# A change to a kernel

A Trainium2 kernel in raw Bass for eight cores. Each change is traced through the code before it is run; then its result is given, and at the end why.

## The inputs

From the reference program:

~~~python
kernel_name = 'mk_prb_d1_jaxref_2048_e792ce'
def setup_inputs(seed: int = 0):
    np.random.seed(seed)
    _w = jnp.asarray
    def _L0_attn_setup():
        import jax, jax.numpy as jnp
        import numpy as np
        BSZ, T, D, N, R = (2, 2048, 2048, 16, 128)
        key = jax.random.key(seed)
        ks = jax.random.split(key, 5)
        x = jax.random.normal(ks[0], (BSZ, T, D), dtype=jnp.float32)
        W_xproj = jax.random.normal(ks[1], (R + 2 * N, D), dtype=jnp.float32) * 0.02
        W_dt = jax.random.normal(ks[2], (D, R), dtype=jnp.float32) * 0.02
        b_dt = jnp.exp(jax.random.uniform(ks[3], (D,), minval=np.log(0.001), maxval=np.log(0.1)).astype(jnp.float32))
        A_log = jax.random.normal(ks[4], (D, N), dtype=jnp.float32) * 0.01
        D_param = jnp.ones((D,), dtype=jnp.float32)
        return {'x': x, 'W_xproj': W_xproj, 'W_dt': W_dt, 'b_dt': b_dt, 'A_log': A_log, 'D_param': D_param}
    _L0_attn_in = _L0_attn_setup()
    def _L0_ffn_setup():
        import jax, jax.numpy as jnp
        import numpy as np
        @jax.custom_vjp
        def ste_sign(x):
            return jnp.sign(x)
        def _ste_fwd(x):
            return (jnp.sign(x), None)
        def _ste_bwd(_, g):
            return (g,)
        ste_sign.defvjp(_ste_fwd, _ste_bwd)
        D_MODEL = 2048
        D_HIDDEN = 8192
        key = jax.random.key(seed)
        k_x, k_up, k_dn = jax.random.split(key, 3)
        x = jax.random.normal(k_x, (2, 2048, D_MODEL), dtype=jnp.float32)
        up_weight = jax.random.normal(k_up, (D_HIDDEN, D_MODEL), dtype=jnp.float32) * 0.02
        down_weight = jax.random.normal(k_dn, (D_MODEL, D_HIDDEN), dtype=jnp.float32) * 0.02
        up_scale = jnp.ones((D_HIDDEN,), dtype=jnp.float32)
        down_scale = jnp.ones((D_MODEL,), dtype=jnp.float32)
        output_scale = jnp.ones((1,), dtype=jnp.float32)
        return {'x': x, 'up_weight': up_weight, 'down_weight': down_weight, 'up_scale': up_scale, 'down_scale': down_scale, 'output_scale': output_scale}
    _L0_ffn_in = _L0_ffn_setup()
    _d = {
        "L0_attn_x": _L0_attn_in["x"],
        "L0_attn_W_xproj": _L0_attn_in["W_xproj"],
        "L0_attn_W_dt": _L0_attn_in["W_dt"],
        "L0_attn_b_dt": _L0_attn_in["b_dt"],
        "L0_attn_A_log": _L0_attn_in["A_log"],
        "L0_attn_D_param": _L0_attn_in["D_param"],
        "L0_ffn_up_weight": _L0_ffn_in["up_weight"],
        "L0_ffn_down_weight": _L0_ffn_in["down_weight"],
        "L0_ffn_up_scale": _L0_ffn_in["up_scale"],
        "L0_ffn_down_scale": _L0_ffn_in["down_scale"],
        "L0_ffn_output_scale": _L0_ffn_in["output_scale"],
    }
    _x0 = _d["L0_attn_x"]
    _d["L0_attn_x"] = jax.random.normal(jax.random.fold_in(jax.random.key(seed), 1), (16, 2048, 2048), dtype=_x0.dtype)
    del _x0
    return _d
~~~

## The kernel

This version passes the check below. Parts that the changes do not touch are left out, as marked.

~~~python
import numpy as np
import ml_dtypes
from contextlib import ExitStack
import concourse.bass as bass
import concourse.mybir as mybir
from concourse.bass_utils import run_bass_kernel_spmd
F32 = mybir.dt.float32
BF16 = mybir.dt.bfloat16
FP8 = mybir.dt.float8e4
AF = mybir.ActivationFunctionType
ALU = mybir.AluOpType
AX = mybir.AxisListType
B_CORE = 2
T = 2048
D = 2048
N = 16
HID = 8192
TT = 512
NT = (B_CORE * T) // TT
SEQ = T // TT
NDC = D // 128
NJ = HID // 128
UPT = NJ + 64
STEPS = NT * NDC
NPOS = STEPS * N
NP = NPOS // 2
PPS = N // 2
NU = NT * UPT
LB = 3
NFB = 3
NWR = 4
NLD = 3
GAP0 = 2.45
SA = NDC + 4
GAP = (NPOS + 12 - UPT * GAP0) / (NU - UPT)
H_LO = -60
H_HI = 2 * NPOS + 160
def unit_pos(m):
    return GAP0 * min(m, UPT) + GAP * max(m - UPT, 0)
def half(pos):
    return max(H_LO, int(np.floor(2 * pos + 1e-6)))
def by_half(positions):
    out = {}
    for i, pos in enumerate(positions):
        out.setdefault(half(pos), []).append(i)
    return out
def is_up(m):
    return m % UPT < NJ
def is_last_down(m):
    return m % UPT >= NJ and (m % UPT - NJ) % 4 == 3
def f_step(m):
    return (m // UPT) * NDC + (m % UPT - NJ) // 4
def bank_uses():
    out, n = [], -1
    for m in range(NU):
        if is_up(m) or (m % UPT - NJ) % 4 == 0:
            n += 1
        out.append(n)
    return out
def f_positions():
    out, pos = [], -100
    for m in range(NU):
        if is_last_down(m):
            pos = max(unit_pos(m) + 6, pos + 3)
            out.append(pos)
    return out
def ln_spots(k):
    return [256 * (k - 1) + 96 + 16 * a + b for a in range(8) for b in (7, 11)]
def plan_loads():
    jobs = []
    for k in range(1, NT):
        for i in range(8):
            jobs.append((256 * (k - 1) + 30 + 6 * i, "stat", k, i))
        for j in range(8):
            jobs.append((ln_spots(k)[2 * j] - 2, "norm", k, j))
    for m in range(UPT):
        for hf in range(2):
            jobs.append((unit_pos(m) - 1, "sign", m, hf))
    jobs.sort(key=lambda j: j[0])
    free = [-1000] * NLD + [-1000] * 3 + [-190] * 4 + [unit_pos(NJ) + 1] * 4
    until = ([1e9] * NLD + [unit_pos(4 * q - 2) for q in (5, 6, 7)]
             + [unit_pos(4 * q - 2) for q in (12, 13, 14, 15)] + [unit_pos(UPT) - 8] * 4)
    turns = [0] * len(free)
    rows = []
    for pos, kind, a, b in jobs:
        e = min((e for e in range(len(free)) if pos < until[e]), key=lambda e: free[e])
        rows.append((kind, a, b, e, turns[e], free[e] + 1, pos))
        turns[e] += 1
        free[e] = pos
    return rows, turns
def carries(k):
    return k % SEQ != SEQ - 1
def carried_steps(s):
    k = s // NDC
    return NDC * (k - k // SEQ - 1) + s % NDC + 1
def in_bank(P):
    return P < SA * PPS and P % PPS in (2, 3, 4)
def st_no(P):
    k = P // 128
    n = 128 * (k - k // SEQ) + P % 128 + 1
    return n - sum(in_bank(i) for i in range(min(P + 1, SA * PPS)))
def first_no(s, n):
    q = carried_steps(s)
    before = (q - 1) + (q - 1 + NDC - 1) // NDC
    return before + 1 + (n >= N // 2 and s % NDC == 0)
def build_nc():
    nc = bass.Bass("TRN2", target_bir_lowering=False, dynamic_dma_scratch_size=4096)
    def dram(name, shape, dt, kind):
        return nc.dram_tensor(name, shape, dt, kind=kind).ap()
# ... lines 110 to 114 left out
    dpar_d = dram("dpar", [128, NDC], F32, "ExternalInput")
    usc_d = dram("usc", [128, NJ], F32, "ExternalInput")
    dsc_d = dram("dsc", [128, NDC], F32, "ExternalInput")
    osc_d = dram("osc", [128, 1], F32, "ExternalInput")
    w_d = dram("w", [UPT, 128, 2048], F32, "ExternalInput")
    idb_d = dram("identb", [128, 128], BF16, "ExternalInput")
    cv_d = dram("cvals", [128, 5], F32, "ExternalInput")
    xt_d = dram("xt", [D, B_CORE * T], F32, "ExternalInput")
    out_d = dram("out", [D, B_CORE * T], F32, "ExternalOutput")
    scr_w = dram("scr_w", [UPT, 128, 2048], FP8, "Internal")
    scr_x = dram("scr_x", [NT, 4, 128, NDC * 128], BF16, "Internal")
    scr_y = dram("scr_y", [D, B_CORE * T], F32, "Internal")
    scr_bc = dram("scr_bc", [NT, 32 * TT], BF16, "Internal")
    stk = ExitStack()
    def sb(name, shape, dt):
        return stk.enter_context(nc.sbuf_tensor(name, shape, dt))
    def pst(name, shape, dt):
        return stk.enter_context(nc.psum_tensor(name, shape, dt))
    def sem(name):
        return stk.enter_context(nc.semaphore(name))
    with stk:
        xn = sb("xn", [128, NDC * TT], BF16)
        xs = sb("xs", [128, NDC * 128], BF16)
        bct = sb("bct", [128, 32 * TT], BF16)
        hid = sb("hid", [128, NJ * TT], BF16)
        w_t = sb("w_t", [128, 2 * 2048], F32)
        acc = sb("acc", [128, 2 * 2048], F32)
# ... lines 142 to 144 left out
        xc = sb("xc", [128, 2 * TT], BF16)
        ld = sb("ld", [128, NLD * 1024], F32)
        xnt = sb("xnt", [128, 2 * 512], BF16)
        xq = sb("xq", [128, 3 * TT], F32)
# ... lines 149 to 159 left out
        dpar_sb = sb("dpar_sb", [128, NDC], F32)
        usc_sb = sb("usc_sb", [128, NJ], F32)
        dsos = sb("dsos", [128, NDC], F32)
        osc_sb = sb("osc_sb", [128, 1], F32)
        cv_sb = sb("cv_sb", [128, 5], F32)
# ... lines 165 to 171 left out
        hidf = hid[:, :].bitcast(F32)
        xnf = xn[:, :].bitcast(F32)
        wx_f, wdt_f = hidf[:, 0:2560], hidf[:, 2560:4608]
        xn_v = xn[:, :].rearrange("p (s c t) -> p s c t", s=4, c=NDC)
        bc0 = zf[0:32, 0:256].bitcast(BF16)
        rows, turns = plan_loads()
        NPL = len(turns)
        place = ([ld[:, i * 1024:(i + 1) * 1024] for i in range(NLD)]
                 + [hidf[:, q * 1024:(q + 1) * 1024] for q in (5, 6, 7, 12, 13, 14, 15)]
                 + [xnf[:, q * 1024:(q + 1) * 1024] for q in range(4)])
        loads_at = by_half([r[5] for r in rows])
        uses_at = by_half([r[6] for r in rows])
        units_at = by_half([unit_pos(m) for m in range(NU)])
        evac_at = by_half([unit_pos(m) + 2.9 for m in range(NU)])
        turn = bank_uses()
        f_pos = f_positions()
        o_add_at = by_half(f_pos)
        y_load_at = by_half([max(p - 8, 16 * s + 34) for s, p in enumerate(f_pos)])
        o_store_at = by_half([p + 2 for p in f_pos])
        w_store_at = by_half([unit_pos(m) + 0.6 for m in range(UPT)])
        w_load_at = by_half([unit_pos(m + UPT - NWR) + 2.1 for m in range(NU - UPT)])
        xn_load_at = by_half([max(unit_pos((k - 1) * UPT + NJ) + 1, 256 * (k - 1) + 224)
                              if k > 1 else unit_pos(UPT) - 7 for k in range(1, NT)])
        s_x0 = [sem(f"s_x0{i}") for i in range(4)]
        s_cst = sem("s_cst")
        s_ld = [sem(f"s_ld{i}") for i in range(NPL)]
        s_wl = [sem(f"s_wl{i}") for i in range(NWR)]
        s_ws = [sem(f"s_ws{i}") for i in range(NWR)]
        s_xss, s_bs, s_xn = sem("s_xss"), sem("s_bs"), sem("s_xn")
        s_xc = [sem("s_xc0"), sem("s_xc1")]
        s_bct = [sem(f"s_bct{i}") for i in range(6)]
        s_xt = [sem("s_xt0"), sem("s_xt1"), sem("s_xt2")]
        s_ys = [sem("s_ys0"), sem("s_ys1"), sem("s_ys2")]
        s_os = [sem("s_os0"), sem("s_os1")]
        s_zf = [sem("s_zf0"), sem("s_zf1")]
        s_dpair = [sem("s_dpair0"), sem("s_dpair1")]
        s_dadd = [None, sem("s_dadd1"), sem("s_dadd2")]
        s_xT, s_prj, s_dmm, s_mm = sem("s_xT"), sem("s_prj"), sem("s_dmm"), sem("s_mm")
        s_junk, s_xnt, s_dr0 = sem("s_junk"), sem("s_xnt"), sem("s_dr0")
# ... lines 211 to 217 left out
        s_scan, s_w, s_prod = sem("s_scan"), sem("s_w"), sem("s_prod")
# ... lines 219 to 221 left out
        s_wcast, s_lnsum, s_lnvar, s_lnnmr = (sem("s_wcast"), sem("s_lnsum"), sem("s_lnvar"),
                                              sem("s_lnnmr"))
        s_u, s_Bu, s_padd, s_fold = sem("s_u"), sem("s_Bu"), sem("s_padd"), sem("s_fold")
        s_y1, s_y = sem("s_y1"), sem("s_y")
        def x0(ts):
            return hidf[:, 8192 + ts * 2048:8192 + (ts + 1) * 2048]
        def wslot(m):
            return wr[:, (m % NWR) * 2048:(m % NWR + 1) * 2048]
        def dslot(s):
            return delta[:, (s % 2) * TT:(s % 2 + 1) * TT]
        def xslot(s):
            return xc[:, (s % 2) * TT:(s % 2 + 1) * TT]
        def uslot(s):
            return u_t[:, (s % 2) * TT:(s % 2 + 1) * TT]
        def tslot(s):
            return xq[:, (s % 3) * TT:(s % 3 + 1) * TT]
        def zslot(s):
            return zf[:, (s % 2) * TT:(s % 2 + 1) * TT]
        def aslot(s):
            return acc[:, (s % 2) * 2048:(s % 2 + 1) * 2048]
        def gslot(s, i):
            return w_t[:, ((3 * s + i) % 2) * 2048:((3 * s + i) % 2 + 1) * 2048]
        def pair_bank(P):
            return ps_h[:, (P % 2) * 1024:(P % 2 + 1) * 1024]
        def by_state(t):
            return t.rearrange("p (n t) -> p n t", n=2)
        def rows_of(t, s):
            k, c = divmod(s, NDC)
            return t[c * 128:(c + 1) * 128, k * TT:(k + 1) * TT]
        def blocks(t):
            return t.rearrange("p (b c) -> p b c", b=4)
        def group_free(G):
            s, i = divmod(G, 3)
            if s < SA:
                return s_padd, 3 * s + 2 * i - 1
            return s_dadd[i], 16 * (s - SA + 1)
        def used(row):
            kind, a, i = row[:3]
            if kind == "stat":
                return s_junk, 8 + 16 * (a - 1) + 2 * i + 2
            if kind == "norm":
                return s_xnt, 16 * a + 2 * i + 2
            return s_sg, 2 * a + i + 1
        def last_used(e):
            return used([r for r in rows if r[3] == e][-1])
        before = {(r[3], r[4] + 1): used(r) for r in rows}
# ... lines 268 to 273 left out
        def tensor_program():
# ... lines 275 to 300 left out
            for h in range(H_LO, H_HI):
# ... lines 302 to 337 left out
                for m in units_at.get(h, ()):
# ... lines 339 to 341 left out
                    else:
                        pe.wait_ge(s_wl[m % NWR], 16 * ((m - UPT) // NWR + 1))
                    q = (j - NJ) % 4
                    if j < NJ or q == 0:
# ... lines 346 to 353 left out
                    if j == 0 and k:
                        pe.wait_ge(s_xn, 64 * k)
                    if NJ <= j < NJ + 4:
                        pe.wait_ge(s_relu, NJ * k + 16 * q + 16)
                    b = turn[m] % NFB
                    for i in range(16):
# ... lines 360 to 366 left out
        def scalar_program():
# ... lines 368 to 377 left out
            def mean_square(k):
                act.wait_ge(s_lnsum, k + 1)
                act.mul(ln[:, 24:28], ln[:, 20:24], -1.0 / D).then_inc(s_lnm, 1)
                act.mul(ln[:, 28:32], ln[:, 16:20], 1.0 / D).then_inc(s_lnm, 1)
                act.wait_ge(s_lnm, 2 * k + 2)
                act.activation(ln[:, 32:36], ln[:, 24:28], AF.Square).then_inc(s_lnm2, 1)
            def rstd(k):
                act.wait_ge(s_lnvar, k + 1)
                act.activation(ln[:, 40:44], ln[:, 36:40], AF.Ln,
                               bias=cv_sb[:, 0:1]).then_inc(s_lnl, 1)
                act.wait_ge(s_lnl, k + 1)
                act.activation(ln[:, 44:48], ln[:, 40:44], AF.Exp,
                               scale=cv_sb[:, 1:2]).then_inc(s_lnrstd, 1)
# ... lines 391 to 404 left out
            for i in range(16):
# ... lines 406 to 410 left out
                               scale=ln[:, 44 + ts:45 + ts],
                               bias=ln[:, 48 + ts:49 + ts]).then_inc(s_xnt, 1)
                if i == 1:
                    act.activation(negA[:, :], negA[:, :], AF.Exp).then_inc(s_negA, 1)
                    act.wait_ge(s_negA, 1)
                    act.mul(negA[:, :], negA[:, :], cv_sb[:, 2:3]).then_inc(s_negA, 1)
                    act.mul(dsos[:, :], dsos[:, :], osc_sb[:, 0:1]).then_inc(s_ds, 1)
                    act.wait_ge(s_negA, 2)
                    act.wait_ge(s_ds, 1)
            act.wait_ge(s_prj, 2)
            act.copy(dr[:, 0:TT], ps_f[:, 0:512]).then_inc(s_dr0, 1)
            for h in range(H_LO, H_HI):
                s, o = divmod(h + 33, 32)
                if o == 0 and 0 <= s < STEPS:
                    c = s % NDC
                    act.wait_ge(s_dmm, s + 1)
                    if s >= 2:
                        act.wait_ge(s_u, s - 1)
                        act.wait_ge(s_dA, 3 * PPS * (s - 1))
                    act.activation(dslot(s), ps_m[:, :], AF.Exp,
                                   bias=bdt_sb[:, c:c + 1]).then_inc(s_sp, 1)
                    act.wait_ge(s_sp, s + 1)
                    act.activation(dslot(s), dslot(s), AF.Ln, bias=1.0).then_inc(s_delta, 1)
                    if s // NDC % SEQ:
                        act.wait_ge(s_delta, s + 1)
# ... lines 436 to 438 left out
                k, o = h // 512 + 1, h % 512 - 192
                if 1 <= k < NT and o == -32:
                    mean_square(k)
                if 1 <= k < NT and o == -24:
                    rstd(k)
                if 1 <= k < NT and 0 <= o < 256 and o % 32 in (18, 26):
                    i = o // 32 * 2 + (o % 32 == 26)
                    ts, g = divmod(i, 4)
                    act.wait_ge(s_xT, 16 * k + i + 1)
                    if g == 0 and (k > 1 or ts):
                        act.wait_ge(s_xss, 16 * (4 * k + ts))
                        act.wait_ge(s_prj, 2 + 4 * (k - 1) + ts)
                    act.copy(xs[:, g * 512:(g + 1) * 512], ps_tr[:, 0:512]).then_inc(s_xs, 1)
                if 1 <= k < NT and 0 <= o < 256 and o % 64 == 61:
                    ts = o // 64
                    act.wait_ge(s_prj, 2 + 4 * (k - 1) + ts + 1)
                    if ts == 0 and k > 1:
                        act.wait_ge(s_dmm, NDC * (k - 1))
                    if k > 1 or ts:
                        act.wait_ge(s_bs, 16 * (1 + 4 * (k - 1) + ts))
                    at = (k % 2) * TT + ts * 128
                    act.copy(dr[:, at:at + 128], ps_m[:, 0:128]).then_inc(s_drbc, 1)
                    act.copy(bc[:, :], ps_m[0:32, 128:256]).then_inc(s_drbc, 1)
                for r in uses_at.get(h, ()):
# ... lines 463 to 474 left out
                    elif kind == "norm":
# ... lines 476 to 479 left out
                        for e in range(2):
                            if i:
                                act.wait_ge(s_xT, 16 * a + 2 * i + e - 1)
                            act.activation(xnt[:, e * 512:(e + 1) * 512],
                                           buf[:, e * 512:(e + 1) * 512], AF.Identity,
                                           scale=ln[:, 44 + ts:45 + ts],
                                           bias=ln[:, 48 + ts:49 + ts]).then_inc(s_xnt, 1)
                    else:
                        if i == 0 and a >= NWR:
                            act.wait_ge(s_mm, a - NWR + 1)
# ... lines 490 to 492 left out
                for back, half in ((14, 0), (-2, 1)):
                    s, o = divmod(h + back, 32)
                    if o == 0 and 0 <= s < STEPS and s // NDC % SEQ:
                        k, c = divmod(s, NDC)
                        if half and c:
                            continue
                        lo, hi = (half * N // 2, (half + 1) * N // 2) if c == 0 else (0, N)
                        act.wait_ge(s_u, s + 1)
                        if c == 0:
# ... lines 502 to 516 left out
                if o == 0 and 0 <= P < NP:
                    s, j = divmod(P, PPS)
                    if j == 0:
                        act.wait_ge(s_delta, s + 1)
                    for e in range(2):
                        col = 2 * P % (NDC * N) + e
                        act.activation(pair_bank(P)[:, e * TT + 1:(e + 1) * TT],
                                       dslot(s)[:, 1:TT], AF.Exp,
                                       scale=negA[:, col:col + 1]).then_inc(s_dA, 1)
                    act.copy(by_state(pair_bank(P))[:, :, 0], cv_sb[:, 3:5]).then_inc(s_dA, 1)
                    if s // NDC % SEQ:
                        k, c = divmod(s, NDC)
                        if j in (0, 4):
                            act.wait_ge(s_first, first_no(s, 2 * j))
                        f = (s % 2) * N + 2 * j
                        act.copy(by_state(Bu[:, P % LB * 1024:(P % LB + 1) * 1024])[:, :, 0],
                                 dA0[:, f:f + 2]).then_inc(s_put, 1)
                s, o = divmod(h - 1, 32)
                if o == 0 and 0 <= s < STEPS:
                    c = s % NDC
                    act.wait_ge(s_sp, min(s + 2, STEPS))
                    act.wait_ge(s_xc[s % 2], 16 * (s // 2 + 1))
                    act.activation(ps_m[:, :], xslot(s), AF.Identity,
                                   scale=dpar_sb[:, c:c + 1]).then_inc(s_dx, 1)
                for m in evac_at.get(h, ()):
                    j = m % UPT
                    b = turn[m] % NFB
                    if is_up(m):
                        act.wait_ge(s_mm, m + 1)
                        if m == 0:
# ... lines 547 to 549 left out
                        if m in (20, 24, 28):
                            act.wait_ge(*last_used(m // 4 - 2))
                        if m in (48, 52, 56, 60):
                            act.wait_ge(*last_used(m // 4 - 6))
                        act.activation(hid[:, j * TT:(j + 1) * TT],
                                       ps_f[:, b * 512:(b + 1) * 512], AF.Relu,
                                       scale=usc_sb[:, j:j + 1]).then_inc(s_relu, 1)
        def vector_program():
# ... lines 558 to 565 left out
            for i in range(16):
                ts, g = divmod(i, 4)
                dve.wait_ge(s_xT, i + 1)
                dve.tensor_copy(xn[:, ts * 2048 + g * 512:ts * 2048 + (g + 1) * 512],
                                ps_trs[i % 2][:, 0:512]).then_inc(s_ev0, 1)
            dve.wait_ge(s_prj, 1)
            dve.tensor_copy(bc0, ps_f[0:32, 512:1024]).then_inc(s_bc0, 1)
            for h in range(H_LO, H_HI):
                P, o = divmod(h, 4)
                if o == 0 and 0 <= P < NP:
                    s, j = divmod(P, PPS)
                    k, c = divmod(s, NDC)
                    b = P % LB
                    dve.wait_ge(s_dA, 3 * P + 3)
                    dve.wait_ge(s_Bu, P + 1)
                    if k % SEQ:
                        dve.wait_ge(s_put, PPS * (carried_steps(s) - 1) + j + 1)
                    bank = pair_bank(P)
                    dve.tensor_tensor_scan(bank, bank, Bu[:, b * 1024:(b + 1) * 1024], 0.0,
                                           ALU.mult, ALU.add).then_inc(s_scan, 1)
                    half = aslot(s)[:, j % 2 * 1024:(j % 2 + 1) * 1024]
                    if j < 2:
                        to = half
                        if j == 0 and s >= 2:
                            dve.wait_ge(s_y, s - 1)
                    elif in_bank(P):
                        to = bank
                    else:
                        i = j // 2 - 1
                        to = gslot(s, i)[:, j % 2 * 1024:(j % 2 + 1) * 1024]
                        if s < SA:
                            if j == 5 and s:
                                dve.wait_ge(*group_free(3 * s - 1))
                        elif (3 * s + i - 2) % 3 == 0 and 3 * s + i - 2 >= 3 * SA:
                            dve.wait_ge(s_dpair[j % 2], 16 * (s - SA + 1))
                        elif j % 2 == 0:
                            dve.wait_ge(*group_free(3 * s + i - 2))
                    if c == 0 and j in (0, 1, 4):
                        if k == 0:
                            dve.wait_ge(s_bct[{0: 1, 1: 3, 4: 5}[j]], 16)
                        elif j != 1:
                            dve.wait_ge(s_bct[{0: 1, 4: 3}[j]], 16 * (k + 1))
                    dve.wait_ge(s_scan, P + 1)
                    of_c = bct[:, (16 + 2 * j) * TT:(18 + 2 * j) * TT]
                    if in_bank(P):
                        col = 2 * P % (NDC * N)
                        n = 3 * s + j - 1
                        dve.tensor_copy(st[:, col:col + 2],
                                        by_state(bank)[:, :, TT - 1]).then_inc(s_st0, 1)
                        dve.wait_ge(s_st0, n)
                        dve.tensor_tensor(to, bank, of_c, ALU.mult).then_inc(s_prod, 1)
                        dve.wait_ge(s_prod, n)
                        dve.wait_ge(s_w, P - 1)
                        dve.tensor_tensor(half, bank, half, ALU.add).then_inc(s_w, 1)
                    else:
                        dve.tensor_tensor(to, bank, of_c, ALU.mult).then_inc(s_w, 1)
                for s in o_add_at.get(h, ()):
                    c = s % NDC
                    m = s // NDC * UPT + NJ + 4 * c + 3
                    b = turn[m] % NFB
                    dve.wait_ge(s_mm, m + 1)
                    dve.wait_ge(s_zf[s % 2], 16 * (s // 2 + 1))
                    if s == 0:
                        dve.wait_ge(s_ds, 1)
                    dve.scalar_tensor_tensor(zslot(s), ps_f[:, b * 512:(b + 1) * 512],
                                             dsos[:, c:c + 1], zslot(s),
                                             ALU.mult, ALU.add).then_inc(s_oadd, 1)
                s, o = divmod(h - 6, 32)
                if o == 0 and 0 <= s < STEPS:
                    dve.wait_ge(s_dx, s + 1)
                    dve.wait_ge(s_xt[s % 3], 16 * (s // 3 + 1))
                    dve.tensor_tensor(tslot(s), ps_m[:, :], tslot(s), ALU.add).then_inc(s_t, 1)
        def gpsimd_program():
            pool = nc.gpsimd
            def sums(k):
                pool.wait_ge(s_junk, 8 + 16 * k)
                if k == 0:
                    pool.wait_ge(s_sum0, 8)
                a = ln[:, 0:16].rearrange("p (c h) -> p c h", h=2)
                pool.tensor_tensor(ln[:, 16:24], a[:, :, 0], a[:, :, 1],
                                   ALU.add).then_inc(s_lnsum, 1)
            def variance(k):
                pool.wait_ge(s_lnm2, k + 1)
                pool.tensor_tensor(ln[:, 36:40], ln[:, 28:32], ln[:, 32:36],
                                   ALU.subtract).then_inc(s_lnvar, 1)
            def shift(k):
                pool.wait_ge(s_lnrstd, k + 1)
                pool.tensor_tensor(ln[:, 48:52], ln[:, 24:28], ln[:, 44:48],
                                   ALU.mult).then_inc(s_lnnmr, 1)
# ... lines 655 to 660 left out
            for h in range(H_LO, H_HI):
                k, o = h // 512 + 1, h % 512
                if 1 <= k < NT and o == 156:
                    sums(k)
                if 1 <= k < NT and o == 164:
                    variance(k)
                if 1 <= k < NT and o == 172:
                    shift(k)
                s, o = divmod(h + 17, 32)
                if o == 0 and 0 <= s < STEPS:
                    pool.wait_ge(s_delta, s + 1)
                    pool.wait_ge(s_xc[s % 2], 16 * (s // 2 + 1))
                    if s >= 2:
                        pool.wait_ge(s_Bu, PPS * (s - 1))
                        if (s - 2) // NDC % SEQ:
                            pool.wait_ge(s_q0, first_no(s - 2, N - 1))
                    pool.tensor_tensor(uslot(s), dslot(s), xslot(s), ALU.mult).then_inc(s_u, 1)
                    if s // NDC % SEQ:
# ... lines 679 to 681 left out
                        pool.wait_ge(s_dA0, q)
                        pool.wait_ge(s_st, st_no(PPS * (s - NDC) + 7))
                        if s < NDC + SA:
                            pool.wait_ge(s_st0, 3 * (s - NDC) + 3)
                        pool.tensor_tensor(d0, d0, st[:, c * N:(c + 1) * N],
                                           ALU.mult).then_inc(s_cp, 1)
                for back, half in ((11, 0), (-5, 1)):
                    s, o = divmod(h + back, 32)
                    if o == 0 and 0 <= s < STEPS and s // NDC % SEQ:
                        k, c = divmod(s, NDC)
                        if half and c:
                            continue
                        lo, hi = (half * N // 2, (half + 1) * N // 2) if c == 0 else (0, N)
                        b = (s % 2) * N
                        pool.wait_ge(s_cp, carried_steps(s))
# ... lines 697 to 700 left out
                if o == 0 and 0 <= P < NP:
                    s, j = divmod(P, PPS)
                    k, c = divmod(s, NDC)
                    if j == 0:
                        pool.wait_ge(s_u, s + 1)
                    if c == 0 and j in (0, 1, 4):
                        if k == 0:
                            pool.wait_ge(s_bct[{0: 0, 1: 2, 4: 4}[j]], 16)
                        elif j != 1:
                            pool.wait_ge(s_bct[{0: 0, 4: 2}[j]], 16 * (k + 1))
                    if P >= LB:
                        pool.wait_ge(s_scan, P - LB + 1)
                    b = P % LB
                    t0 = 1 if k % SEQ else 0
                    pool.tensor_tensor(
                        by_state(Bu[:, b * 1024:(b + 1) * 1024])[:, :, t0:TT],
                        uslot(s)[:, t0:TT].unsqueeze(1).to_broadcast([128, 2, TT - t0]),
                        by_state(bct[:, 2 * j * TT:(2 * j + 2) * TT])[:, :, t0:TT],
                        ALU.mult).then_inc(s_Bu, 1)
                P, o = divmod(h - 1, 4)
                s, j = divmod(P, PPS)
                if o == 0 and 0 <= s < SA and j >= 5:
                    half = aslot(s)[:, j % 2 * 1024:(j % 2 + 1) * 1024]
                    pool.wait_ge(s_w, P + 1)
                    if j == 7:
                        pool.wait_ge(s_padd, 3 * s + 1)
                    pool.tensor_tensor(half, half,
                                       gslot(s, j // 2 - 1)[:, j % 2 * 1024:(j % 2 + 1) * 1024],
                                       ALU.add).then_inc(s_padd, 1)
                for at, e in ((9, 0), (13, 1)):
                    s, o = divmod(h - at, 32)
                    if o == 0 and SA <= s < STEPS:
                        pool.wait_ge(s_w, 8 * s + 3 + e)
                        pool.dma_start(aslot(s)[:, e * 1024:(e + 1) * 1024],
                                       gslot(s, 0)[:, e * 1024:(e + 1) * 1024],
                                       accum_op=ALU.add).then_inc(s_dpair[e], 16)
                s, o = divmod(h - 25, 32)
                if o == 0 and SA <= s < STEPS:
                    pool.wait_ge(s_w, 8 * s + 6)
                    for e in range(2):
                        pool.wait_ge(s_dpair[e], 16 * (s - SA + 1))
                    pool.dma_start(aslot(s), gslot(s, 1), accum_op=ALU.add).then_inc(s_dadd[1], 16)
                s, o = divmod(h - 37, 32)
                if o == 0 and SA <= s < STEPS:
                    pool.wait_ge(s_w, 8 * s + 8)
                    pool.wait_ge(s_dadd[1], 16 * (s - SA + 1))
                    pool.dma_start(aslot(s), gslot(s, 2), accum_op=ALU.add).then_inc(s_dadd[2], 16)
                s, o = divmod(h - 49, 32)
                if o == 0 and 0 <= s < STEPS:
                    a = aslot(s)
                    if s < SA:
                        pool.wait_ge(s_padd, 3 * s + 3)
                    else:
                        pool.wait_ge(s_dadd[2], 16 * (s - SA + 1))
                    pool.tensor_tensor(a[:, 0:1024], a[:, 0:1024], a[:, 1024:2048],
                                       ALU.add).then_inc(s_fold, 1)
                s, o = divmod(h - 53, 32)
                if o == 0 and 0 <= s < STEPS:
                    pool.wait_ge(s_fold, s + 1)
                    pool.wait_ge(s_t, s + 1)
                    pool.tensor_tensor(tslot(s), tslot(s), aslot(s)[:, 0:TT],
                                       ALU.add).then_inc(s_y1, 1)
                s, o = divmod(h - 57, 32)
                if o == 0 and 0 <= s < STEPS:
                    pool.wait_ge(s_y1, s + 1)
                    pool.tensor_tensor(tslot(s), tslot(s), aslot(s)[:, TT:2 * TT],
                                       ALU.add).then_inc(s_y, 1)
        def sync_program():
            sp = nc.sync
            for ts in range(4):
                sp.dma_start(x0(ts), x_d[ts * 128:(ts + 1) * 128, :]).then_inc(s_x0[ts], 16)
            def load_row(r):
                kind, a, i, e, t = rows[r][:5]
                if t:
                    sp.wait_ge(*before[e, t])
                elif e >= NLD + 7:
                    sp.wait_ge(s_mm, NJ)
                elif e >= NLD + 3:
                    sp.wait_ge(s_xnt, 16)
                    sp.wait_ge(s_sum0, 8)
                if kind == "sign":
                    of = w_d[a, :, i * 1024:(i + 1) * 1024]
                else:
                    row = a * TT + (i // 2) * 128
                    of = x_d[row:row + 128, (i % 2) * 1024:(i % 2 + 1) * 1024]
# ... lines 786 to 789 left out
            for ts in range(4):
                sp.wait_ge(s_ev0, 4 * ts + 4)
                sp.dma_start(scr_x[0, ts], xn[:, ts * 2048:(ts + 1) * 2048]).then_inc(s_xss, 16)
            sp.wait_ge(s_bc0, 1)
            sp.dma_start(scr_bc[0].rearrange("(r t) -> r t", r=32), bc0).then_inc(s_bs, 16)
            def load_bct(k, lo, hi, i):
                sp.dma_start(bct[:, lo * TT:hi * TT],
                             scr_bc[k, lo * TT:hi * TT].partition_broadcast(128)
                             ).then_inc(s_bct[i], 16)
            for h in range(H_LO, H_HI):
# ... lines 800 to 802 left out
                s, o = divmod(h + 34, 32)
                if o == 0 and 0 <= s < STEPS:
                    k, c = divmod(s, NDC)
                    if c == 0:
                        sp.wait_ge(s_xss, 64 * (k + 1))
                    if s >= 2:
                        sp.wait_ge(s_dx, s - 1)
                        sp.wait_ge(s_u, s - 1)
                    sp.dma_start(blocks(xslot(s)),
                                 scr_x[k, :, :, c * 128:(c + 1) * 128].rearrange(
                                     "b p t -> p b t")).then_inc(s_xc[s % 2], 16)
                if h == -48:
# ... lines 815 to 819 left out
                o = h - 512 * k
                if 1 <= k < NT and o == -30:
                    sp.wait_ge(s_bs, 16 * (1 + 4 * k))
                    sp.wait_ge(s_Bu, 128 * k - 4)
                    if (k - 1) % SEQ:
                        sp.wait_ge(s_q0, first_no(NDC * k - 1, N - 1))
                    load_bct(k, 0, 8, 0)
                if 1 <= k < NT and o == -17:
                    sp.wait_ge(s_w, 128 * k - 4)
                    load_bct(k, 16, 24, 1)
                if 1 <= k < NT and o == -13:
                    sp.wait_ge(s_Bu, 128 * k)
                    load_bct(k, 8, 16, 2)
                if 1 <= k < NT and o == 0:
                    sp.wait_ge(s_w, 128 * k)
                    load_bct(k, 24, 32, 3)
                for m in w_store_at.get(h, ()):
                    sp.wait_ge(s_sg, 2 * m + 2)
                    sp.dma_start(scr_w[m], wslot(m)).then_inc(s_ws[m % NWR], 16)
                k, o = h // 512 + 1, h % 512 - 192
                if 1 <= k < NT and 0 <= o < 256 and o % 64 == 58:
                    ts = o // 64
                    sp.wait_ge(s_xs, 16 * (k - 1) + 4 * ts + 4)
                    sp.dma_start(scr_x[k, ts], xs[:, :]).then_inc(s_xss, 16)
                if 1 <= k < NT and 0 <= o < 256 and o % 64 == 62:
                    ts = o // 64
                    sp.wait_ge(s_drbc, 8 * (k - 1) + 2 * ts + 2)
                    sp.dma_start(scr_bc[k].rearrange("(r t) -> r t", r=32)[
                        :, ts * 128:(ts + 1) * 128], bc[:, :]).then_inc(s_bs, 16)
                for i in xn_load_at.get(h, ()):
                    k = i + 1
                    sp.wait_ge(s_mm, (k - 1) * UPT + NJ)
                    sp.wait_ge(s_xss, 64 * (k + 1))
                    if k == 1:
                        for e in range(NLD + 7, NLD + 11):
                            if turns[e]:
                                sp.wait_ge(*last_used(e))
                    for ts in range(4):
                        sp.dma_start(xn[:, ts * 2048:(ts + 1) * 2048],
                                     scr_x[k, ts]).then_inc(s_xn, 16)
                for i in w_load_at.get(h, ()):
                    m = i + UPT
                    sp.wait_ge(s_mm, m - NWR + 1)
                    if i < NWR:
                        sp.wait_ge(s_ws[m % NWR], 16 * (UPT // NWR))
                    sp.dma_start(wslot(m), scr_w[m % UPT]).then_inc(s_wl[m % NWR], 16)
                s, o = divmod(h + 8, 32)
                if o == 0 and 0 <= s < STEPS:
                    if s >= 3:
                        sp.wait_ge(s_ys[s % 3], 16 * (s // 3))
                    sp.dma_start(tslot(s), rows_of(xt_d, s)).then_inc(s_xt[s % 3], 16)
                s, o = divmod(h - 60, 32)
                if o == 0 and 0 <= s < STEPS:
                    sp.wait_ge(s_y, s + 1)
                    sp.dma_start(rows_of(scr_y, s), tslot(s)).then_inc(s_ys[s % 3], 16)
                for s in y_load_at.get(h, ()):
                    sp.wait_ge(s_ys[s % 3], 16 * (s // 3 + 1))
                    if s >= 2:
                        sp.wait_ge(s_os[s % 2], 16 * (s // 2))
                    else:
                        sp.wait_ge(s_bs, 16)
                    sp.dma_start(zslot(s), rows_of(scr_y, s)).then_inc(s_zf[s % 2], 16)
                for s in o_store_at.get(h, ()):
                    sp.wait_ge(s_oadd, s + 1)
                    sp.dma_start(rows_of(out_d, s), zslot(s)).then_inc(s_os[s % 2], 16)
            for i in range(3):
                sp.wait_ge(s_ys[i], 16 * ((STEPS - i + 2) // 3))
            for i in range(2):
                sp.wait_ge(s_os[i], 16 * (STEPS // 2))
            for i in range(2):
                sp.wait_ge(s_dpair[i], 16 * (STEPS - SA))
                sp.wait_ge(s_dadd[i + 1], 16 * (STEPS - SA))
        sync_program()
        scalar_program()
        tensor_program()
        vector_program()
        gpsimd_program()
    return nc
def _pack_inputs(W_xproj, W_dt, b_dt, A_log, D_param, up_w, dn_w, us, ds, osf):
    f32 = np.float32
    wx = np.ascontiguousarray(
        np.asarray(W_xproj, f32).T.reshape(16, 128, 160)
        .transpose(1, 0, 2).reshape(128, 16 * 160))
    wdt = np.ascontiguousarray(np.asarray(W_dt, f32).T)
# ... lines 904 to 943 left out
~~~

## The check

Each version is built for the chip and then run in the instruction-level simulator with its race detector on. The run must end, and the outputs must be finite and agree with the reference within bounds. A version can fail by a data race, a semaphore race, a deadlock, NaN or inf, wrong values, a read of memory that it has not written, or a refusal by the build. The simulator fills memory that was never written with NaN and refuses most reads of bytes that still belong to an earlier tile.

## Change 1, to the kernel above

~~~diff
--- before.py
+++ after.py
@@ -93,8 +93,14 @@
 def carried_steps(s):
     k = s // NDC
     return NDC * (k - k // SEQ - 1) + s % NDC + 1
+def early(s):
+    return s < SA or s == STEPS - 1
 def in_bank(P):
-    return P < SA * PPS and P % PPS in (2, 3, 4)
+    return early(P // PPS) and P % PPS in (2, 3, 4)
+def bank_no(s):
+    return 3 * s if s < SA else 3 * SA
+def direct(s):
+    return s >= STEPS - 2
 def st_no(P):
     k = P // 128
     n = 128 * (k - k // SEQ) + P % 128 + 1
@@ -190,8 +196,10 @@
         o_store_at = by_half([p + 2 for p in f_pos])
         w_store_at = by_half([unit_pos(m) + 0.6 for m in range(UPT)])
         w_load_at = by_half([unit_pos(m + UPT - NWR) + 2.1 for m in range(NU - UPT)])
-        xn_load_at = by_half([max(unit_pos((k - 1) * UPT + NJ) + 1, 256 * (k - 1) + 224)
-                              if k > 1 else unit_pos(UPT) - 7 for k in range(1, NT)])
+        xn_load_at = by_half([max(unit_pos((k - 1) * UPT + NJ) + 1 + 6 * ts,
+                                  256 * (k - 1) + 135 + 32 * ts)
+                              if k > 1 else unit_pos(UPT) - 7
+                              for k in range(1, NT) for ts in range(4)])
         s_x0 = [sem(f"s_x0{i}") for i in range(4)]
         s_cst = sem("s_cst")
         s_ld = [sem(f"s_ld{i}") for i in range(NPL)]
@@ -420,7 +428,7 @@
             act.wait_ge(s_prj, 2)
             act.copy(dr[:, 0:TT], ps_f[:, 0:512]).then_inc(s_dr0, 1)
             for h in range(H_LO, H_HI):
-                s, o = divmod(h + 33, 32)
+                s, o = divmod(h + 27, 32)
                 if o == 0 and 0 <= s < STEPS:
                     c = s % NDC
                     act.wait_ge(s_dmm, s + 1)
@@ -531,7 +539,7 @@
                         f = (s % 2) * N + 2 * j
                         act.copy(by_state(Bu[:, P % LB * 1024:(P % LB + 1) * 1024])[:, :, 0],
                                  dA0[:, f:f + 2]).then_inc(s_put, 1)
-                s, o = divmod(h - 1, 32)
+                s, o = divmod(h - 6, 32)
                 if o == 0 and 0 <= s < STEPS:
                     c = s % NDC
                     act.wait_ge(s_sp, min(s + 2, STEPS))
@@ -593,7 +601,10 @@
                     else:
                         i = j // 2 - 1
                         to = gslot(s, i)[:, j % 2 * 1024:(j % 2 + 1) * 1024]
-                        if s < SA:
+                        if s == STEPS - 1:
+                            if j in (5, 6):
+                                dve.wait_ge(*group_free(3 * s - 1 if j == 5 else 3 * s - 2))
+                        elif s < SA:
                             if j == 5 and s:
                                 dve.wait_ge(*group_free(3 * s - 1))
                         elif (3 * s + i - 2) % 3 == 0 and 3 * s + i - 2 >= 3 * SA:
@@ -609,7 +620,7 @@
                     of_c = bct[:, (16 + 2 * j) * TT:(18 + 2 * j) * TT]
                     if in_bank(P):
                         col = 2 * P % (NDC * N)
-                        n = 3 * s + j - 1
+                        n = bank_no(s) + j - 1
                         dve.tensor_copy(st[:, col:col + 2],
                                         by_state(bank)[:, :, TT - 1]).then_inc(s_st0, 1)
                         dve.wait_ge(s_st0, n)
@@ -624,13 +635,18 @@
                     m = s // NDC * UPT + NJ + 4 * c + 3
                     b = turn[m] % NFB
                     dve.wait_ge(s_mm, m + 1)
-                    dve.wait_ge(s_zf[s % 2], 16 * (s // 2 + 1))
+                    if direct(s):
+                        dve.wait_ge(s_y, s + 1)
+                        dve.wait_ge(s_os[s % 2], 16 * (s // 2))
+                    else:
+                        dve.wait_ge(s_zf[s % 2], 16 * (s // 2 + 1))
                     if s == 0:
                         dve.wait_ge(s_ds, 1)
                     dve.scalar_tensor_tensor(zslot(s), ps_f[:, b * 512:(b + 1) * 512],
-                                             dsos[:, c:c + 1], zslot(s),
+                                             dsos[:, c:c + 1],
+                                             tslot(s) if direct(s) else zslot(s),
                                              ALU.mult, ALU.add).then_inc(s_oadd, 1)
-                s, o = divmod(h - 6, 32)
+                s, o = divmod(h - 10, 32)
                 if o == 0 and 0 <= s < STEPS:
                     dve.wait_ge(s_dx, s + 1)
                     dve.wait_ge(s_xt[s % 3], 16 * (s // 3 + 1))
@@ -719,37 +735,37 @@
                         ALU.mult).then_inc(s_Bu, 1)
                 P, o = divmod(h - 1, 4)
                 s, j = divmod(P, PPS)
-                if o == 0 and 0 <= s < SA and j >= 5:
+                if o == 0 and 0 <= s < STEPS and early(s) and j >= 5:
                     half = aslot(s)[:, j % 2 * 1024:(j % 2 + 1) * 1024]
                     pool.wait_ge(s_w, P + 1)
                     if j == 7:
-                        pool.wait_ge(s_padd, 3 * s + 1)
+                        pool.wait_ge(s_padd, bank_no(s) + 1)
                     pool.tensor_tensor(half, half,
                                        gslot(s, j // 2 - 1)[:, j % 2 * 1024:(j % 2 + 1) * 1024],
                                        ALU.add).then_inc(s_padd, 1)
                 for at, e in ((9, 0), (13, 1)):
                     s, o = divmod(h - at, 32)
-                    if o == 0 and SA <= s < STEPS:
+                    if o == 0 and SA <= s < STEPS - 1:
                         pool.wait_ge(s_w, 8 * s + 3 + e)
                         pool.dma_start(aslot(s)[:, e * 1024:(e + 1) * 1024],
                                        gslot(s, 0)[:, e * 1024:(e + 1) * 1024],
                                        accum_op=ALU.add).then_inc(s_dpair[e], 16)
                 s, o = divmod(h - 25, 32)
-                if o == 0 and SA <= s < STEPS:
+                if o == 0 and SA <= s < STEPS - 1:
                     pool.wait_ge(s_w, 8 * s + 6)
                     for e in range(2):
                         pool.wait_ge(s_dpair[e], 16 * (s - SA + 1))
                     pool.dma_start(aslot(s), gslot(s, 1), accum_op=ALU.add).then_inc(s_dadd[1], 16)
                 s, o = divmod(h - 37, 32)
-                if o == 0 and SA <= s < STEPS:
+                if o == 0 and SA <= s < STEPS - 1:
                     pool.wait_ge(s_w, 8 * s + 8)
                     pool.wait_ge(s_dadd[1], 16 * (s - SA + 1))
                     pool.dma_start(aslot(s), gslot(s, 2), accum_op=ALU.add).then_inc(s_dadd[2], 16)
                 s, o = divmod(h - 49, 32)
                 if o == 0 and 0 <= s < STEPS:
                     a = aslot(s)
-                    if s < SA:
-                        pool.wait_ge(s_padd, 3 * s + 3)
+                    if early(s):
+                        pool.wait_ge(s_padd, bank_no(s) + 3)
                     else:
                         pool.wait_ge(s_dadd[2], 16 * (s - SA + 1))
                     pool.tensor_tensor(a[:, 0:1024], a[:, 0:1024], a[:, 1024:2048],
@@ -847,16 +863,13 @@
                     sp.dma_start(scr_bc[k].rearrange("(r t) -> r t", r=32)[
                         :, ts * 128:(ts + 1) * 128], bc[:, :]).then_inc(s_bs, 16)
                 for i in xn_load_at.get(h, ()):
-                    k = i + 1
+                    k, ts = i // 4 + 1, i % 4
                     sp.wait_ge(s_mm, (k - 1) * UPT + NJ)
-                    sp.wait_ge(s_xss, 64 * (k + 1))
-                    if k == 1:
-                        for e in range(NLD + 7, NLD + 11):
-                            if turns[e]:
-                                sp.wait_ge(*last_used(e))
-                    for ts in range(4):
-                        sp.dma_start(xn[:, ts * 2048:(ts + 1) * 2048],
-                                     scr_x[k, ts]).then_inc(s_xn, 16)
+                    sp.wait_ge(s_xss, 64 * k + 16 * (ts + 1))
+                    if k == 1 and turns[NLD + 7 + ts]:
+                        sp.wait_ge(*last_used(NLD + 7 + ts))
+                    sp.dma_start(xn[:, ts * 2048:(ts + 1) * 2048],
+                                 scr_x[k, ts]).then_inc(s_xn, 16)
                 for i in w_load_at.get(h, ()):
                     m = i + UPT
                     sp.wait_ge(s_mm, m - NWR + 1)
@@ -869,10 +882,12 @@
                         sp.wait_ge(s_ys[s % 3], 16 * (s // 3))
                     sp.dma_start(tslot(s), rows_of(xt_d, s)).then_inc(s_xt[s % 3], 16)
                 s, o = divmod(h - 60, 32)
-                if o == 0 and 0 <= s < STEPS:
+                if o == 0 and 0 <= s < STEPS and not direct(s):
                     sp.wait_ge(s_y, s + 1)
                     sp.dma_start(rows_of(scr_y, s), tslot(s)).then_inc(s_ys[s % 3], 16)
                 for s in y_load_at.get(h, ()):
+                    if direct(s):
+                        continue
                     sp.wait_ge(s_ys[s % 3], 16 * (s // 3 + 1))
                     if s >= 2:
                         sp.wait_ge(s_os[s % 2], 16 * (s // 2))
@@ -883,12 +898,12 @@
                     sp.wait_ge(s_oadd, s + 1)
                     sp.dma_start(rows_of(out_d, s), zslot(s)).then_inc(s_os[s % 2], 16)
             for i in range(3):
-                sp.wait_ge(s_ys[i], 16 * ((STEPS - i + 2) // 3))
+                sp.wait_ge(s_ys[i], 16 * ((STEPS - 2 - i + 2) // 3))
             for i in range(2):
                 sp.wait_ge(s_os[i], 16 * (STEPS // 2))
             for i in range(2):
-                sp.wait_ge(s_dpair[i], 16 * (STEPS - SA))
-                sp.wait_ge(s_dadd[i + 1], 16 * (STEPS - SA))
+                sp.wait_ge(s_dpair[i], 16 * (STEPS - 1 - SA))
+                sp.wait_ge(s_dadd[i + 1], 16 * (STEPS - 1 - SA))
         sync_program()
         scalar_program()
         tensor_program()
~~~

### Trace

1. The hunks, in order.
 - `early`, `bank_no` and `direct` are added, and `in_bank` now also holds for step 127 (STEPS = 128, SA = 20).
 - `xn_load_at` becomes one entry per (k, ts).
 - ACT softplus moves from h = 32s-33 to 32s-27 (`delta`, `ps_m`).
 - ACT `s_dx` work moves from 32s+1 to 32s+6.
 - DVE step 127 gets its own `gslot` waits, and `n` uses `bank_no`.
 - DVE output add reads `tslot` for steps 126 and 127, waiting on `s_y` and `s_os`.
 - DVE `s_t` add moves from 32s+6 to 32s+10.
 - Pool `s_padd` adds run for step 127, and accumulating DMAs stop at 126.
 - The fold waits use `early` and `bank_no`.
 - SP issues xn loads singly, skips `scr_y` traffic for 126 and 127, and has new final counts.

2. `in_bank` for P = 1018, 1019, 1020. In `st_no`, the sum runs over `range(min(P + 1, SA * PPS))`, at most 160, so step 127 does not enter it. The printed wait uses `st_no(PPS * (s - NDC) + 7)` with s-16 at most 111. Counts hold.

3. Does the step 127 `tensor_copy` into `st` overwrite a state still needed? Its columns are 2P % 256 = 244 to 249, inside c = 15. Pool reads `st[:, c * N:(c + 1) * N]` for s = 127 and increments `s_cp`. Pool's next stage waits `s_cp`; ACT waits `s_first` before `s_put`; the scan waits `s_put`. The lines joining `s_cp` to `s_first` are partly left out, but the put copies `dA0`, whose start value is formed from that product, and they are unchanged. No later step has c = 15, so nobody reads the new values. Closed as far as printed lines go.

4. Semaphore counts in the bank path. Steps 0 to 19 make 60 increments of `s_st0` and `s_prod`. At 127, `n = bank_no(s) + j - 1` gives 61, 62, 63 for j = 2, 3, 4. The copy precedes the in-place multiply through `s_st0`; the multiply precedes the add through `s_prod`. The add also waits `s_w` at P-1, so the writer of the same half two pairs back has finished. Each P still gives one `s_w`. The multiply and the add each take one PSUM tensor and one SBUF tensor, so neither has two PSUM inputs.

5. `w_t` slots at 127. `gslot` uses (381+i) % 2: j = 5 has i = 1, slot 0; j = 6 and 7 have i = 2, slot 1. The last slot 0 user is G = 380 (step 126, i = 2), and j = 5 waits `group_free(380)` = `s_dadd[2]` at 16·107. The last slot 1 user is G = 379 (126, i = 1), and j = 6 waits `s_dadd[1]` at 16·107. G = 381 is no longer written. DMAs run for steps 20 to 126, which is 107, so both waits can be met. j = 7 follows j = 6's wait on DVE.

6. Pool adds at 127. `s_padd` was 60; j = 5, 6, 7 bring 61, 62, 63. j = 7 shares the odd half with j = 5 and waits 61; fold waits 63. `s_w` at P+1 puts the DVE half and the product before each add. `aslot(127)` shares with 125, and DVE j = 0 waits `s_y` 126, which covers every earlier DMA there. Could this block? DVE j = 5 sits at h = 4084 and needs the Pool DMA issued at 4069, whose `s_w` need is 1016, produced before. Padd at 4085, 4089 and 4093 needs DVE up to 4092. No loop appears; the hidden Pool lines for `Bu` are unchanged and served the same interleaving in steps 0 to 19.

7. xn loads. For k = 2, unit position 192 is about 438.3, so the loads fall at 439.3, 445.3, 455 and 487, h = 878, 890, 910, 974. The stores are at h = 762, 826, 890, 954, all earlier on SP. k = 7: the ts 3 load is at 1767 and its first unit near 1810. For k = 1 all four sit at 306.6.

8. Can `s_xss >= 64k + 16(ts+1)` pass on another store's increments? The Trainium skill warns that overlapping DMAs on one semaphore can fill a count. Here ACT waits `s_xss` 16·(4k+ts) before refilling `xs`, and the next store waits that refill, so store ts+1 starts only after store ts has landed. For k = 1, ts = 0, 80 needs this store and the four k = 0 stores all complete. Exact. `s_xn` is only read at 64k, and loads of k+1 issue after up units of k, which waited for it.

9. Who frees each xn quarter? The wait `s_mm` at (k-1)·128+64 covers matmul reads. For k = 1, place NLD+7+q is `xnf[:, q*1024:...]`, exactly bf16 quarter q, and its own `last_used` is awaited.

10. Moved ACT and DVE work. `s_dx` of s waits `s_sp` s+2, made by softplus(s+1) at 32s+5; the add into `ps_m` is at 32s+6, after it on the same queue. At the old place, 32s+1, ACT would have blocked on itself; both moved together. DVE's read at 32s+10 follows. For s = 127 the minimum gives 128. Pool's `u` for s is at 32s-17, after softplus at 32s-27, and ACT's stage waiting `s_u` at 32s-14 follows.

11. Does the later use of `ps_m` meet the projections? The `dr` copies fall at 32s+29, after the read at 32s+10. PE's waits are left out, but they are unchanged, and the order of the uses is the same: softplus, `s_dx`, `s_t`, projection. The `dA` offset is partly left out; a lead beyond 27 halves would be needed to place it before softplus, yet `pair_bank` holds only two pairs, about 8 halves.

12. Direct outputs. f positions for 126 and 127 are about 2056.2 and 2064.0, h = 4112 and 4128, against Pool y at 4089 and 4121. `s_y` 127 and 128 order the `tslot` writes. `s_os[s % 2]` at 16·63 frees `zslot` of 124 and 125. No xt load reuses these `tslot` buffers. The operand is SBUF fp32 beside one PSUM input, legal by the Trainium skill's one-PSUM-input rule.

13. Final counts. `s_ys`: 126 stores, 42 each; (126-i+2)//3 = 42, 42, 42. xt loads for 126 and 127 wait 42. `s_os` is 64 each. `s_dpair` and `s_dadd` are 107 each. H_HI = 4256 covers 4132.

14. No fault follows from the printed lines. The riskiest new access is the reuse of `w_t` slots in step 127, closed by `dve.wait_ge(*group_free(3 * s - 1 if j == 5 else 3 * s - 2))`. The residual risk lies in unprinted PE and ACT waits around `ps_m`. The forecast is a pass.

Verdict before the run: it passes the check (chance of passing: 86 in 100).

### Result

The version passed the check. It also gave the right result on a Trainium2 chip.

## Why change 1 passed

A near version failed with a data race:

~~~text
RaceCondition: Single-core race (core 0)
WRITE(w_t) without proper synchronization with prior op READ(w_t) that updates s_dadd2 to 1712, but this WRITE only waited on s_dadd2 >= 1696. The prior op is SDMA packets on SWDGE queue 0 (qPoolDynamic) engines 0,1,2,3,4,5,6,7,8,9,10,11,12,13,14,15 (#427 on engine 0).
Prior Instruction I-49170 :  PL DMACopy out=[dt.float32@acc_set:[[4096, 128], [1, 2048]]] in=[dt.float32@w_t_set:[[4096, 128], [1, 2048]]] queue=qPoolDynamic mode=Copy oob_is_err=True cce_op=AluOpType.add single_packet=False ant_dge_precooked=False  update:S[s_dadd2]+=16
[cut]
~~~

From that version to this one:

~~~diff
--- before.py
+++ after.py
@@ -604,5 +604,5 @@
                         if s == STEPS - 1:
                             if j in (5, 6):
-                                dve.wait_ge(*group_free(3 * s - 2 if j == 5 else 3 * s - 1))
+                                dve.wait_ge(*group_free(3 * s - 1 if j == 5 else 3 * s - 2))
                         elif s < SA:
                             if j == 5 and s:
~~~

It holds because step 127 waits for the last DMA reader of each `w_t` slot it rewrites. `gslot(s, i)` picks slot (3s+i) % 2. Pair j = 5 (i = 1) writes slot 0, and j = 6 and 7 (i = 2) write slot 1. Slot 0's last reader is group 380 (step 126, i = 2), freed by `s_dadd[2]` at 16·107 = 1712. Slot 1's is group 379 (step 126, i = 1), freed by `s_dadd[1]` at 1712. The passing line `group_free(3 * s - 1 if j == 5 else 3 * s - 2)` gives j = 5 group 380 and j = 6 group 379.

The near version swapped them. Its j = 5 waited on `s_dadd[1]`, while the step 126 DMA that raises `s_dadd2` to 1712 could still read slot 0. The message says this: the write had waited only on `s_dadd2` >= 1696, which is 16·106, the step 125 DMA. DVE had made that wait itself at step 126, j = 4, where `dve.wait_ge(*group_free(3 * s + i - 2))` names group 377 (step 125, i = 2); the `dve.wait_ge(s_y, s - 1)` at j = 0 of step 127 covers no later `s_dadd[2]` DMA. The message is cut before it names the racing write, but the code leaves only the j = 5 multiply, which is step 127's only write of slot 0.

The rule comes from the code: the write must be ordered after the completion of the DMA that last read the slot.

The trace in hindsight. The forecast was right. Step 5 decided it: it matched j = 5 to group 380 and j = 6 to group 379, the pairing that the near version's message confirms from the other side. One wording is false, without effect on the verdict: step 10 speaks of an add into `ps_m` at 32s+6, but that `AF.Identity` activation overwrites `ps_m` with the scaled input, and the add is DVE's at 32s+10, into `tslot`. Steps 3 and 11 rested partly on left-out lines: the route from `s_cp` to `s_first` and the PE waits around `ps_m`; step 11 also inferred the `dA` lead from the two pair banks. Step 6 took the hidden Pool lines as unchanged. The pass settles in the simulator the doubts about `ps_m` order and about blocking at step 127, and the chip gave the right result too.

To carry over. When a final step drops one group from a two-slot rotation, recompute for each remaining write which slot it takes and which DMA last read it, and check that a wait ahead of it proves that DMA complete.
